# A change to a kernel

A Trainium2 kernel in raw Bass. Each change is traced through the code before it is run; then its result is given, and at the end why.

## The kernel

This version passes the check below. Parts that the changes do not touch are left out, as marked.

~~~python
from contextlib import ExitStack
import concourse.bass as bass
from concourse import mybir
ALU = mybir.AluOpType
ACT = mybir.ActivationFunctionType
F32 = mybir.dt.float32
F32R = mybir.dt.float32r
I32 = mybir.dt.int32
AX = mybir.AxisListType
P = 128
EPS = 1e-5
FAR = 60000.0
# ... lines 13 to 22 left out
def gps_layer(nc, x, src, dst, gnn_w, attn_l, attn_r, wq, wkv, wproj, bproj,
              gate_w, gate_b, w1, b1, w2, b2, out):
    N, D = x.shape
    H, DH = attn_l.shape
    E, _, F = w1.shape
    QH = 8
    QD = D // QH
    KC = D // P
    T, J = 125, 4
    TS = T * J
    NS = N // TS
# ... lines 34 to 39 left out
    NF = F // P
    HW = DH + E
    TW = H * HW + H
    XW = TW + H + E
    MW = D + E
# ... lines 45 to 50 left out
    def sb_in(stack, name, shape, dt=F32):
        return stack.enter_context(nc.sbuf_tensor(name, shape, dt))
    def ps_in(stack, name, shape):
        return stack.enter_context(nc.psum_tensor(name, shape, F32))
    def sem_in(stack, name):
        return stack.enter_context(nc.semaphore(name))
    def tok(t, s, w):
        return t[bass.ds(s * TS, TS), :].rearrange("(p j) w -> p j w", j=J)
# ... lines 59 to 63 left out
    with base:
        def sb(name, shape, dt=F32):
            return sb_in(base, name, shape, dt)
        ident = sb("ident", [P, P])
        mhalf = sb("mhalf", [P, J])
        x_sb = sb("x_sb", [T, 2, J, D])
        wv_t = sb("wv_t", [P, KC, D])
# ... lines 71 to 100 stand in the diff
            st6 = sb1("st6", [T, J, 6])
            mv = sb1("mv", [T, J, 2])
            rstd = sb1("rstd", [T, J])
            xn = sb1("xn", [T, J, D])
            xn_hi = sb1("xn_hi", [T, 2, J, GW], F32R)
# ... lines 106 to 112 stand in the diff
            k_lo = sb1("k_lo", [T, J, D], F32R)
            tab_sb = sb1("tab_sb", [T, 2, J, XW])
            std1 = sb1("std1", [T, 2, J])
            psT = [ps_in(ph, f"psT{c}", [P, 512]) for c in range(KC)]
            psG = [ps_in(ph, f"psG{c}", [P, 512]) for c in range(KC)]
            psR = [ps_in(ph, f"psR{c}", [P, 512]) for c in range(4)]
# ... lines 119 to 141 left out
            s_xn_ready = sem_in(ph, "s_xn_ready")
            s_xnhi_ready = sem_in(ph, "s_xnhi_ready")
            s_xnlo_ready = sem_in(ph, "s_xnlo_ready")
# ... lines 145 to 159 stand in the diff
            s_tab_ready = sem_in(ph, "s_tab_ready")
            s_tab_out0 = sem_in(ph, "s_tab_out0")
            s_tab_out1 = sem_in(ph, "s_tab_out1")
# ... lines 163 to 166 left out
            def _(sp):
# ... lines 168 to 170 left out
                for n, w in enumerate((wq, wkv[0:D, :], wkv[D:2 * D, :], wproj)):
                    sp.dma_start(wqkvp[:, n, :, :], w.rearrange("(c p) i -> p c i", p=P)).then_inc(s_w_in, 16)
                sp.dma_start(wg_raw, gnn_w.rearrange("(c p) o -> p c o", p=P)).then_inc(s_w_in, 16)
                sp.dma_start(gate_in, gate_w.rearrange("(c p) e -> p c e", p=P)).then_inc(s_w_in, 16)
# ... lines 175 to 178 left out
                def step(s, par, h, last, load):
                    if load:
                        sp.wait_ge(s_xn_ready, s + 1)
                        load_x(s + 2, par)
                    sp.wait_ge(s_tab_ready, J * (s + 1))
                    sp.dma_start(tok(table, s, TW), tab_sb[:, par, :, 0:TW]).then_inc(tab_out[par], 16)
                    sp.dma_start(tok(table_l, s, H), tab_sb[:, par, :, TW:TW + H]).then_inc(tab_out[par], 16)
# ... lines 186 to 193 left out
                sp.wait_ge(tab_out[0], 32 * (NS // 2 + 1))
                sp.wait_ge(tab_out[1], 32 * (NS // 2))
                sp.wait_ge(s_empty_out, 16 * (E * ROWS // (P * J)))
            @block.gpsimd
            def _(pool):
# ... lines 199 to 203 left out
                nc.gpsimd.memset(g_pair, 0.0).then_inc(s_prep_set, 1)
# ... lines 205 to 213 left out
                def rstd_of(s):
# ... lines 215 to 217 left out
                    nc.gpsimd.tensor_scalar(rstd[:, :], mv[:, :, 1], EPS, None, ALU.add).then_inc(s_var_ready, 1)
# ... lines 219 to 231 left out
            def _(act):
                def xn_high(s, par):
                    act.wait_ge(s_xn_ready, s + 1)
                    act.activation(xn_hi[:, par, :, 0:D], xn[:, :, :], ACT.Copy).then_inc(s_xnhi_ready, 1)
                act.wait_ge(s_const1, 1)
                xn_high(0, 0)
                for n, o in enumerate((wq_hi, wk_hi, wv_t, wp_t)):
                    act.wait_ge(s_w_t, n + 1)
                    act.activation(o[:, :, 0:D], psR[n][:, :].rearrange("p (c o) -> p c o", c=KC), ACT.Copy)\
                       .then_inc(s_wsplit, 1)
                act.wait_ge(s_prep_mm, 1)
                act.activation(wg_t, psG[1][:, :].rearrange("p (c o) -> p c o", c=KC), ACT.Copy).then_inc(s_wgt, 1)
                act.wait_ge(s_wa, 4)
                act.wait_ge(s_prep, 6)
                act.activation(wx_hi[:, :, :], wx_f[:, :, :], ACT.Copy).then_inc(s_wsplit, 1)
                def step(s, par, h, last):
                    act.wait_ge(s_t_done, s + 1)
# ... lines 249 to 262 stand in the diff
                        act.activation(k_hi[:, 2 * n:2 * n + 2, :], kf[:, n, :, :], ACT.Copy).then_inc(s_khi_done, 1)
                    if not last:
                        act.wait_ge(s_g_done, s)
                        xn_high(s + 1, 1 - par)
                    for j in range(J):
                        act.wait_ge(s_xt_mm, J * s + j + 1)
                        if j == 0:
                            act.wait_ge(tab_out[par], 32 * h)
                            if not (isinstance(s, int) and s < 2):
                                act.wait_ge(s_xl_done, s - 1)
                        act.activation(tab_sb[:, par, j, :], psR[j][0:T, 0:XW], ACT.Copy).then_inc(s_tab_ready, 1)
                over_tiles(act, step, NS)
            @block.vector
            def _(dve):
# ... lines 277 to 300 left out
                def xn_low(s, par):
                    dve.wait_ge(s_xnhi_ready, s + 1)
                    nc.vector.tensor_tensor(xn_lo[:, par, :, 0:D], xn[:, :, :],
                                            xn_hi[:, par, :, 0:D].bitcast(F32), ALU.subtract).then_inc(s_xnlo_ready, 1)
# ... lines 305 to 337 left out
                for n in range(2):
                    dve.wait_ge(s_wa, 2 * n)
                    nc.vector.tensor_tensor(wprod[:, :, :], wg_raw,
                                            attn_bc[:, n:n + 1, :].broadcast_to([P, KC, D]), ALU.mult).then_inc(s_wa, 1)
                    dve.wait_ge(s_wa, 2 * n + 1)
                    nc.vector.tensor_reduce(wx_f[:, :, H * HW + n * H:H * HW + (n + 1) * H],
                                            wprod[:, :, :].rearrange("p c (h d) -> p c h d", h=H),
                                            axis=AX.X, op=ALU.add).then_inc(s_wa, 1)
                dve.wait_ge(s_prep_mm, 3)
                for c in range(KC):
                    nc.vector.tensor_copy(wx_f[:, c, 0:H * HW].rearrange("p (h w) -> p h w", h=H)[:, :, DH:HW],
                                          psG[0][:, 32 + c * H * E:32 + (c + 1) * H * E].rearrange("p (h e) -> p h e", h=H))\
                      .then_inc(s_prep, 1)
                for n, (hi, lo) in enumerate(((wq_hi, wq_lo), (wk_hi, wk_lo))):
                    dve.wait_ge(s_wsplit, n + 1)
                    nc.vector.tensor_tensor(lo[:, :, :], psR[n][:, :].rearrange("p (c o) -> p c o", c=KC),
                                            hi[:, :, :].bitcast(F32), ALU.subtract).then_inc(s_wsplit_lo, 1)
                dve.wait_ge(s_wsplit, 5)
                nc.vector.tensor_tensor(wx_lo[:, :, :], wx_f[:, :, :], wx_hi[:, :, :].bitcast(F32),
                                        ALU.subtract).then_inc(s_wsplit_lo, 1)
                def step(s, par, h, last):
                    for c in range(KC):
                        dve.wait_ge(s_hit_done, KC * s + c + 1)
                        nc.vector.tensor_tensor(xt_lo[:, c, :], psT[c][:, 0:TS], xt_hi[:, c, :].bitcast(F32),
                                                ALU.subtract).then_inc(s_lot_done, 1)
                    if not (isinstance(s, int) and s == 0):
# ... lines 364 to 384 stand in the diff
                        dve.wait_ge(s_khi_done, 2 * s + n + 1)
                        nc.vector.tensor_tensor(k_lo[:, 2 * n:2 * n + 2, :], kf[:, n, :, :],
                                                k_hi[:, 2 * n:2 * n + 2, :].bitcast(F32),
                                                ALU.subtract).then_inc(s_klo_done, 1)
                    if not last:
                        dve.wait_ge(s_g_done, s)
                        xn_low(s + 1, 1 - par)
                over_tiles(dve, step, NS)
                x_logits(NS - 1, 0)
                dve.wait_ge(s_g_done, NS)
                for c in range(KC):
                    nc.vector.tensor_copy(g_sb[:, c, :], psG[c][:, 0:GW]).then_inc(s_g_out, 1)
            @block.tensor
            def _(pe):
# ... lines 399 to 405 stand in the diff
                            ins = nc.tensor.transpose(psT[c][:, j * T:(j + 1) * T], xn[:, j, c * P:(c + 1) * P],
                                                      ident[0:T, 0:T])
# ... lines 408 to 410 left out
                for n in range(4):
                    for oc in range(KC):
                        for ic in range(KC):
                            ins = nc.tensor.transpose(psR[n][:, ic * D + oc * P:ic * D + oc * P + P],
                                                      wqkvp[:, n, oc, ic * P:ic * P + P], ident[:, :])
# ... lines 416 to 434 left out
                for ic in range(KC):
                    for oc in range(KC):
                        at = 32 + ic * H * E + oc * 2 * E
                        ins = nc.tensor.matmul(psG[0][:, at:at + 2 * E], wg_t[:, oc, ic * P:ic * P + P], g_pair,
# ... lines 439 to 442 left out
                def step(s, par, h, last):
                    first = isinstance(s, int) and s == 0
# ... lines 445 to 458 stand in the diff
                            for kc in range(KC):
                                ins = nc.tensor.matmul(psR[2 + j // 2][0:T, (j % 2) * D:(j % 2 + 1) * D],
                                                       xt[:, kc, j * T:(j + 1) * T], wgt[:, kc, :],
                                                       start=n == 0, stop=n == 3 * KC - 1)
                                n += 1
# ... lines 464 to 473 stand in the diff
                                ins = nc.tensor.matmul(psR[j][0:T, 0:XW], xt[:, kc, j * T:(j + 1) * T], wgt[:, kc, :],
                                                       start=n == 0, stop=n == 3 * KC - 1)
# ... lines 476 to 479 left out
                    pe.wait_ge(s_khi_done, 2 * (s + 1))
                    pe.wait_ge(s_klo_done, 2 * (s + 1))
# ... lines 482 to 489 left out
                    ins.then_inc(s_g_done, 1)
                over_tiles(pe, step, NS)
# ... lines 492 to 500 stand in the diff
            den = sb2("den", [P, T])
            inv_den = sb2("inv_den", [P, T])
            mix_w = sb2("mix_w", [P, KC, MW])
            ones_r = sb2("ones_r", [2, T], F32R)
            b_col = sb2("b_col", [P, KC, 2])
            bias_a = sb2("bias_a", [2, MW])
            bias_b = sb2("bias_b", [2, MW])
            bias_ah = sb2("bias_ah", [2, MW], F32R)
            bias_bh = sb2("bias_bh", [2, MW], F32R)
            bias_hl = sb2("bias_hl", [2, MW], F32R)
# ... lines 511 to 517 left out
            seen = sb2("seen", [T, E])
            isrc = sb2("isrc", [T, 2, J], I32)
# ... lines 520 to 534 stand in the diff
            mv = sb2("mvb", [T, J, 2])
            std = sb2("std2", [T, J])
# ... lines 537 to 550 left out
            psB = [ps_in(ph, f"psB{c}", [P, 512]) for c in range(KC)]
            psM = ps_in(ph, "psM", [P, J, 512])
            psD = ps_in(ph, "psD", [P, 512])
# ... lines 554 to 567 left out
            s_dve_setup = sem_in(ph, "s_dve_setup")
            s_gt_mm = sem_in(ph, "s_gt_mm")
            s_gt_sb_done = sem_in(ph, "s_gt_sb_done")
            s_bg_mm = sem_in(ph, "s_bg_mm")
            s_mixw_mm = sem_in(ph, "s_mixw_mm")
# ... lines 573 to 578 stand in the diff
            s_b_mm = sem_in(ph, "s_b_mm")
            s_qp_done = sem_in(ph, "s_qp_done")
# ... lines 581 to 596 left out
            s_slots_ready = sem_in(ph, "s_slots_ready")
            x_in, idx_in = [s_x_in0, s_x_in1], [s_idx_in0, s_idx_in1]
# ... lines 599 to 609 stand in the diff
            @block.sync
            def _(sp):
                def idx(t, s):
                    return t[bass.ds(s * TS, TS)].rearrange("(p j) -> p j", j=J)
# ... lines 614 to 622 left out
                sp.dma_start(gate_bc[:, :], gate_b.rearrange("(a e) -> a e", a=1).partition_broadcast(T))\
                  .then_inc(s_c_in, 16)
# ... lines 625 to 631 stand in the diff
                over_steps(sp, step)
                for par in range(2):
                    n = NS // 2 + (1 - par)
# ... lines 635 to 637 left out
            def _(pool):
                def gather(s, par, n):
                    pool.wait_ge(idx_in[par], 32 * n)
                    passed(pool, s_pool_passed)
                    for j in range(J):
                        pool.indirect_dma_start(out=gl[:, par, j, :], out_offset=None, in_=table_l,
                                                in_offset=bass.IndirectOffsetOnAxis(ap=isrc[:, par, j:j + 1], axis=0))\
# ... lines 645 to 676 left out
                def scatter(s, par):
                    pool.wait_ge(s_slots_ready, s + 1)
                    passed(pool, s_pool_passed)
                    for j in range(J):
                        pool.indirect_dma_start(out=rows, in_=xd[:, par, j, :], in_offset=None,
# ... lines 682 to 700 stand in the diff
                def root(s):
                    act.wait_ge(s_aggr2, J * (s + 1))
                    act.wait_ge(s_rstd2, s)
                    act.activation(std[:, :], mv[:, :, 1], ACT.Sqrt, bias=eps2[:, :]).then_inc(s_std2, 1)
                def logit_exp(s):
# ... lines 706 to 715 stand in the diff
            @block.vector
            def _(dve):
                nc.vector.memset(heads[:, :], 0.0)
                nc.vector.memset(ksum_at[:, :, :, :], 0.0)
                nc.vector.memset(ksum[:, :, :], 0.0).then_inc(s_dve_setup, 1)
                dve.wait_ge(s_dve_setup, 1)
                for b in range(P // QD):
                    mine = slice(b * QD, (b + 1) * QD)
                    nc.vector.memset(heads[mine, mine], 1.0)
# ... lines 725 to 727 left out
                ins.then_inc(s_dve_setup, 1)
                dve.wait_ge(s_dve_setup, 2)
                for c in range(KC):
                    for j in range(J):
                        ins = nc.vector.tensor_copy(
# ... lines 733 to 738 stand in the diff
                def den_of(s):
                    dve.wait_ge(s_d_mm, s + 1)
                    nc.vector.tensor_scalar(den[:, :], psD[:, 0:T], 1e-6, None, ALU.max).then_inc(s_den_max, 1)
# ... lines 742 to 752 stand in the diff
                    nc.vector.tensor_tensor(att[:, :, :], gl[:, par, :, :], gx[:, par, :, H * HW:TW], ALU.add)\
                      .then_inc(s_att, 1)
                    dve.wait_ge(s_att, NATT * s + 1)
                    nc.vector.scalar_tensor_tensor(att2[:, :, :], att[:, :, :], 0.01, att[:, :, :], ALU.mult, ALU.max)\
# ... lines 757 to 760 left out
                    nc.vector.tensor_tensor(att2[:, :, :], att2[:, :, :], wide(atm[:, :], H), ALU.subtract)\
                      .then_inc(s_att, 1)
                def att_sum(s, par):
                    dve.wait_ge(s_att_exp, s + 1)
                    nc.vector.tensor_reduce(atm[:, :], att2[:, :, :], axis=AX.X, op=ALU.add).then_inc(s_att, 1)
# ... lines 766 to 771 left out
                    nc.vector.tensor_tensor(pr[:, :, :, :],
                                            gx[:, par, :, 0:H * HW].rearrange("p j (h w) -> p j h w", h=H),
                                            wide(att2[:, :, :], HW), ALU.mult).then_inc(s_pr, 1)
                    dve.wait_ge(s_pr, NPR * s + 1)
                    nc.vector.tensor_tensor(pr2[:, :, :, :], pr[:, :, 0:2, :], pr[:, :, 2:4, :], ALU.add).then_inc(s_pr, 1)
                    dve.wait_ge(s_pr, NPR * s + 2)
                    nc.vector.tensor_tensor(pr4[:, :, :], pr2[:, :, 0, :], pr2[:, :, 1, :], ALU.add).then_inc(s_pr, 1)
                def base_of(s, par, n):
                    dve.wait_ge(s_pr, NPR * (s + 1))
                    dve.wait_ge(x_in[par], 16 * n)
                    nc.vector.tensor_tensor(xg[:, :, :].rearrange("p j (h d) -> p j h d", h=H),
                                            x_sb[:, par, :, :].rearrange("p j (h d) -> p j h d", h=H),
                                            pr4[:, :, 0:DH].rearrange("p j (a d) -> p j a d", a=1)
                                            .broadcast_to([T, J, H, DH]), ALU.add).then_inc(s_xg_done, 1)
# ... lines 786 to 788 left out
                def rows_of(s, par, h):
# ... lines 790 to 792 left out
                    for n in range(2):
                        dve.wait_ge(s_mix_mm, 2 * s + n + 1)
                        nc.vector.tensor_tensor(xd[:, par, 2 * n:2 * n + 2, 0:D], psM[0:T, 2 * n:2 * n + 2, 0:D],
                                                xg[:, 2 * n:2 * n + 2, :], ALU.add).then_inc(s_x2_ready, 1)
                    dve.wait_ge(s_lb_done, s + 1)
                    nc.vector.tensor_tensor(lg[:, :, :], psM[0:T, :, D:MW], lb[:, :, :], ALU.add).then_inc(s_lg, 1)
# ... lines 799 to 808 left out
                def logits(s):
# ... lines 810 to 813 left out
                    nc.vector.tensor_tensor(lg[:, :, :], lg[:, :, :], wide(rstd[:, :], E), ALU.mult).then_inc(s_lg, 1)
                    dve.wait_ge(s_lg, NLG * s + 2)
                    nc.vector.tensor_tensor(lg[:, :, :], lg[:, :, :], gate_bc[:, :].rearrange("p (a e) -> p a e", a=1)
                                            .broadcast_to([T, J, E]), ALU.add).then_inc(s_lg, 1)
                def choose(s):
# ... lines 819 to 822 left out
                    nc.vector.tensor_tensor(lex[:, :, :], lg[:, :, :], wide(lmax[:, :], E), ALU.subtract).then_inc(s_route, 1)
                    dve.wait_ge(s_route, NROUTE * s + 2)
                    nc.vector.tensor_tensor(eqm[:, :, :], eqm[:, :, :], desc[:, :, :], ALU.mult).then_inc(s_route, 1)
# ... lines 826 to 836 left out
                def place(s, par):
                    dve.wait_ge(s_l_exp, s + 1)
                    nc.vector.tensor_reduce(lsum[:, :], lex[:, :, :], axis=AX.X, op=ALU.add).then_inc(s_route, 1)
                    dve.wait_ge(s_pos_mm, s + 1)
                    nc.vector.tensor_tensor(pos[:, :, :], cum[:, 0:J, :],
                                            psC[0:T, 0:E].rearrange("p (a e) -> p a e", a=1).broadcast_to([T, J, E]),
                                            ALU.add).then_inc(s_route, 1)
                    nc.vector.tensor_tensor(seen[:, :], seen[:, :], cum[:, J, :], ALU.add)
                    dve.wait_ge(s_route, NROUTE * s + 9)
                    nc.vector.tensor_tensor(picked[:, :, :], pos[:, :, :], oh[:, :, :], ALU.mult).then_inc(s_route, 1)
# ... lines 847 to 849 left out
                    nc.vector.tensor_reduce(slotf[:, :], picked[:, :, :], axis=AX.X, op=ALU.add).then_inc(s_route, 1)
# ... lines 851 to 853 left out
                    nc.vector.scalar_tensor_tensor(slots[:, par, :], over[:, :], BIG, slotf[:, :], ALU.mult, ALU.add)\
                      .then_inc(s_slots_ready, 1)
                def step(s, par, h, ahead):
# ... lines 857 to 872 stand in the diff
                dve.wait_ge(s_c_in, 16 * 3)
                dve.wait_ge(s_bg_mm, 2)
                nc.vector.tensor_scalar(bias_a[:, D:MW], psD[0:2, 264:264 + E], ident[0:2, 0:1], None, ALU.mult)
                nc.vector.tensor_scalar(bias_b[:, D:MW], psD[0:2, 264:264 + E], ident[0:2, 1:2], None, ALU.mult)\
                  .then_inc(s_dve_setup, 1)
                dve.wait_ge(s_dve_setup, 5)
                nc.vector.tensor_copy(bias_ah[:, :], bias_a[:, :]).then_inc(s_dve_setup, 1)
                nc.vector.tensor_copy(bias_bh[:, :], bias_b[:, :]).then_inc(s_dve_setup, 1)
                dve.wait_ge(s_dve_setup, 7)
                nc.vector.tensor_tensor(bias_b[:, :], bias_b[:, :], bias_bh[:, :].bitcast(F32), ALU.subtract)\
                  .then_inc(s_dve_setup, 1)
                dve.wait_ge(s_dve_setup, 8)
# ... lines 885 to 891 stand in the diff
                over_steps(dve, step)
            @block.tensor
            def _(pe):
                for c in range(KC):
                    for fc in range(KC):
# ... lines 897 to 919 stand in the diff
                for c in range(KC):
                    ins = nc.tensor.matmul(psD[:, 256 + 2 * c:258 + 2 * c], bias_a[0:1, c * P:(c + 1) * P], ones[0:1, 0:2],
# ... lines 922 to 924 left out
                for fc in range(KC):
                    nc.tensor.matmul(psM[:, KC + fc, 0:MW], ctx_t[:, fc, :], wp_t[:, fc, :], start=True, stop=True)\
                      .then_inc(s_mixw_mm, 1)
                pe.wait_ge(s_dve_setup, 4)
# ... lines 929 to 937 stand in the diff
                                                   start=j == 0, stop=j == J - 1)
                        ins.then_inc(s_b_mm, 1)
                def mix(s):
                    pe.wait_ge(s_qp_done, KC * (s + 1))
                    pe.wait_ge(s_x2_ready, 2 * s)
                    if not (isinstance(s, int) and s == 0):
                        pe.wait_ge(s_lg, NLG * s - 2)
                    for j in range(J):
                        nc.tensor.matmul(psM[0:T, j, 0:MW], ones_r[:, :], bias_hl[:, :], start=True, stop=False)
                        for kc in range(KC):
                            ins = nc.tensor.matmul(psM[0:T, j, 0:MW], qp[:, kc, j * T:(j + 1) * T], mix_w[:, kc, :],
                                                   start=False, stop=kc == KC - 1)
                        if j % 2:
                            ins.then_inc(s_mix_mm, 1)
                def positions(s):
                    pe.wait_ge(s_cum_done, J * (s + 1))
                    pe.wait_ge(s_route, NROUTE * s)
                    nc.tensor.matmul(psC[0:T, 0:E], before[0:T, :], cum[:, J, :], start=True, stop=False)
                    nc.tensor.matmul(psC[0:T, 0:E], ones[0:T, :], seen[:, :], start=False, stop=True)\
# ... lines 957 to 973 stand in the diff
        late.close()
        with ExitStack() as ph, nc.Block() as block:
            def sb3(name, shape, dt=F32):
                return sb_in(ph, name, shape, dt)
# ... lines 978 to 996 left out
            xt_hi = sb3("xt3_hi", [P, 2, KC, TS3], F32R)
            xt_lo = sb3("xt3_lo", [P, 2, KC, TS3], F32R)
# ... lines 999 to 1060 left out
            def _(sp):
# ... lines 1062 to 1066 left out
                def load_x(g, slot):
                    sp.dma_start(xr[:, slot, :, :],
                                 rows[bass.ds(g * TS3, TS3), :].rearrange("(p j) w -> p j w", j=J)).then_inc(xr_in[slot], 16)
# ... lines 1070 to 1091 left out
            def _(pool):
                def scatter(n, par):
# ... lines 1094 to 1096 left out
                    for j in range(J):
                        pool.indirect_dma_start(out=out, in_=o_sb[:, par, j, :], in_offset=None,
                                                out_offset=bass.IndirectOffsetOnAxis(ap=tok_i[:, par, j:j + 1], axis=0),
                                                bounds_check=N - 1, oob_is_err=False).then_inc(sc[par], 16)
# ... lines 1101 to 1107 left out
            def _(act):
# ... lines 1109 to 1112 left out
                def split_w2(f, n):
                    act.wait_ge(s_w_in, 32 * n)
                    act.activation(w2_hi[:, f, :], w2_raw[:, f, :], ACT.Copy).then_inc(s_w2hi, 1)
                def root(g):
                    act.wait_ge(s_aggr, J * (g + 1))
                    act.wait_ge(s_rstd_ready, g)
                    act.activation(std[:, :], mv[:, :, 1], ACT.Sqrt, bias=eps_c[0:T3, :]).then_inc(s_std_ready, 1)
# ... lines 1120 to 1126 left out
                def high_t(g, par):
                    act.wait_ge(s_t_done, g + 1)
                    for c in range(KC):
                        act.activation(xt_hi[:, par, c, :], psX[c][:, 0:TS3], ACT.Copy).then_inc(s_hit, 1)
# ... lines 1131 to 1135 left out
                act.activation(b1_sb[:, :], psY[0][0][:, 0:E * NF], ACT.Copy).then_inc(s_b1_set, 1)
# ... lines 1137 to 1148 left out
                def body(e, last):
                    for st in range(ST):
                        g, par = ST * e + st, st % 2
                        end = last and st == ST - 1
                        for f in range(NF):
# ... lines 1154 to 1158 left out
                            act.activation(h_hi[:, f % 4, :], psH[f % 2][:, 0:TS3], ACT.Relu,
                                           bias=b1_sb[:, bass.ds(e * NF + f, 1)]).then_inc(s_hhi_ready, 1)
                            act.activation(hf[:, f % 4, :], psH[f % 2][:, 0:TS3], ACT.Relu,
                                           bias=b1_sb[:, bass.ds(e * NF + f, 1)]).then_inc(s_hf_ready, 1)
# ... lines 1163 to 1184 left out
            def _(dve):
                nc.vector.memset(eps_c[:, :], EPS).then_inc(s_eps_set, 1)
                def split_w1(f, n):
                    dve.wait_ge(s_w1hi, NF * (n - 1) + f + 1)
                    nc.vector.tensor_tensor(w1_lo[:, :, f * P:(f + 1) * P], w1_raw[:, :, f * P:(f + 1) * P],
                                            w1_hi[:, :, f * P:(f + 1) * P].bitcast(F32), ALU.subtract).then_inc(s_w1lo, 1)
                def split_w2(f, n):
                    dve.wait_ge(s_w2hi, NF * (n - 1) + f + 1)
                    nc.vector.tensor_tensor(w2_lo[:, f, :], w2_raw[:, f, :], w2_hi[:, f, :].bitcast(F32),
                                            ALU.subtract).then_inc(s_w2lo, 1)
# ... lines 1195 to 1209 left out
                def low_t(g, par):
                    for c in range(KC):
                        dve.wait_ge(s_hit, KC * g + c + 1)
                        nc.vector.tensor_tensor(xt_lo[:, par, c, :], psX[c][:, 0:TS3], xt_hi[:, par, c, :].bitcast(F32),
                                                ALU.subtract).then_inc(s_lot, 1)
# ... lines 1215 to 1227 left out
                def finite(n):
# ... lines 1229 to 1232 left out
                    nc.vector.tensor_tensor(yc[:, :, :], top[:, :, :], bottom[:, :, :], ALU.subtract).then_inc(s_yz_done, 1)
# ... lines 1234 to 1244 left out
                def with_bias(n, par, e):
                    dve.wait_ge(s_ys_done, 2 * (n - 1))
                    dve.wait_ge(s_w2_mm, NF * n)
                    for pair in range(2):
                        nc.vector.tensor_tensor(yb[:, 2 * pair:2 * pair + 2, :],
                                                psY[par][pair][0:T3, :].rearrange("p (j d) -> p j d", j=2),
                                                b2_bc[:, bass.ds(e, 1), :].broadcast_to([T3, 2, D]),
                                                ALU.add).then_inc(s_yb_done, 1)
                def body(e, last):
                    for st in range(ST):
# ... lines 1255 to 1257 left out
                        for f in range(NF):
# ... lines 1259 to 1264 left out
                            nc.vector.tensor_tensor(h_lo[:, f % 4, :], hf[:, f % 4, :], h_hi[:, f % 4, :].bitcast(F32),
                                                    ALU.subtract).then_inc(s_hlo_ready, 1)
# ... lines 1267 to 1372 left out
~~~

## The check

Each version is built for the chip and then run in the instruction-level simulator with its race detector on. The run must end, and the outputs must be finite and agree with the reference within bounds. A version can fail by a data race, a semaphore race, a deadlock, NaN or inf, wrong values, a read of memory that it has not written, or a refusal by the build. The simulator fills memory that was never written with NaN and refuses most reads of bytes that still belong to an earlier tile.

## Change 1, to the kernel above

~~~diff
--- before.py
+++ after.py
@@ -71,30 +71,30 @@
         wp_t = sb("wp_t", [P, KC, MW])
         g_sb = sb("g_sb", [P, KC, GW])
         gwc = sb("gwc", [P, KC, E])
+        wq_hi = sb("wq_hi", [P, KC, D], F32R)
+        wq_lo = sb("wq_lo", [P, KC, D], F32R)
         xl_all = sb("xl_all", [T, NS, J, E])
         s_pool_passed = sem_in(base, "s_pool_passed")
         s_dve_passed = sem_in(base, "s_dve_passed")
         s_act_passed = sem_in(base, "s_act_passed")
         late = ExitStack()
-        q_all = sb_in(late, "q_all", [P, KC, N])
+        xt_all = sb_in(late, "xt_all", [P, KC, N])
         with ExitStack() as ph, nc.Block() as block:
             def sb1(name, shape, dt=F32):
                 return sb_in(ph, name, shape, dt)
-            wqkvp = q_all[:, 0, N - 4 * KC * D:N].rearrange("p (n c i) -> p n c i", n=4, c=KC)
-            attn_bc = q_all[:, 1, N - 2 * D:N].rearrange("p (n i) -> p n i", n=2)
-            wprod = q_all[:, 1, N - 4 * D:N - 2 * D].rearrange("p (c i) -> p c i", c=KC)
-            wg_raw = q_all[:, 1, N - 6 * D:N - 4 * D].rearrange("p (c i) -> p c i", c=KC)
-            wg_t = q_all[:, 1, N - 8 * D:N - 6 * D].rearrange("p (c i) -> p c i", c=KC)
-            whole = q_all[:, 1, N - 8 * D - P:N - 8 * D]
-            same_d = q_all[:, 1, N - 8 * D - 2 * P:N - 8 * D - P]
-            by_d = q_all[:, 1, N - 8 * D - 2 * P - DH:N - 8 * D - 2 * P]
-            g_pair = q_all[:, 1, N - 9 * D - 2 * P - 2 * E:N - 9 * D - 2 * P]
-            gate_in = q_all[:, 1, N - 10 * D - 2 * P - KC * E:N - 10 * D - 2 * P].rearrange("p (c e) -> p c e", c=KC)
+            wqkvp = xt_all[:, 0, N - 4 * KC * D:N].rearrange("p (n c i) -> p n c i", n=4, c=KC)
+            attn_bc = xt_all[:, 1, N - 2 * D:N].rearrange("p (n i) -> p n i", n=2)
+            wprod = xt_all[:, 1, N - 4 * D:N - 2 * D].rearrange("p (c i) -> p c i", c=KC)
+            wg_raw = xt_all[:, 1, N - 6 * D:N - 4 * D].rearrange("p (c i) -> p c i", c=KC)
+            wg_t = xt_all[:, 1, N - 8 * D:N - 6 * D].rearrange("p (c i) -> p c i", c=KC)
+            whole = xt_all[:, 1, N - 8 * D - P:N - 8 * D]
+            same_d = xt_all[:, 1, N - 8 * D - 2 * P:N - 8 * D - P]
+            by_d = xt_all[:, 1, N - 8 * D - 2 * P - DH:N - 8 * D - 2 * P]
+            g_pair = xt_all[:, 1, N - 9 * D - 2 * P - 2 * E:N - 9 * D - 2 * P]
+            gate_in = xt_all[:, 1, N - 10 * D - 2 * P - KC * E:N - 10 * D - 2 * P].rearrange("p (c e) -> p c e", c=KC)
             wx_f = sb1("wx_f", [P, KC, XW])
             wx_hi = sb1("wx_hi", [P, KC, XW], F32R)
             wx_lo = sb1("wx_lo", [P, KC, XW], F32R)
-            wq_hi = sb1("wq_hi", [P, KC, D], F32R)
-            wq_lo = sb1("wq_lo", [P, KC, D], F32R)
             wk_hi = sb1("wk_hi", [P, KC, D], F32R)
             wk_lo = sb1("wk_lo", [P, KC, D], F32R)
             empty = sb1("empty", [P, RW])
@@ -106,7 +106,6 @@
             xn_lo = sb1("xn_lo", [T, 2, J, GW], F32R)
             xt_hi = sb1("xt_hi", [P, KC, TS], F32R)
             xt_lo = sb1("xt_lo", [P, KC, TS], F32R)
-            eq = sb1("eq", [P, KC, TS])
             ek = sb1("ek", [T, 2, 2, D])
             kf = sb1("kf", [T, 2, 2, D])
             k_hi = sb1("k_hi", [T, J, D], F32R)
@@ -145,15 +144,12 @@
             s_t_done = sem_in(ph, "s_t_done")
             s_hit_done = sem_in(ph, "s_hit_done")
             s_lot_done = sem_in(ph, "s_lot_done")
-            s_q_mm = sem_in(ph, "s_q_mm")
+            s_xt_kept = sem_in(ph, "s_xt_kept")
             s_k_mm = sem_in(ph, "s_k_mm")
             s_xt_mm = sem_in(ph, "s_xt_mm")
             s_g_done = sem_in(ph, "s_g_done")
-            s_eq_exp = sem_in(ph, "s_eq_exp")
             s_ek_exp = sem_in(ph, "s_ek_exp")
-            s_eq_min = sem_in(ph, "s_eq_min")
-            s_ek_min = sem_in(ph, "s_ek_min")
-            s_q_done = sem_in(ph, "s_q_done")
+            s_k_lin = sem_in(ph, "s_k_lin")
             s_k_done = sem_in(ph, "s_k_done")
             s_khi_done = sem_in(ph, "s_khi_done")
             s_klo_done = sem_in(ph, "s_klo_done")
@@ -249,14 +245,15 @@
                     for c in range(KC):
                         act.activation(xt_hi[:, c, :], psT[c][:, 0:TS], ACT.Copy).then_inc(s_hit_done, 1)
                     for c in range(KC):
-                        act.wait_ge(s_q_mm, KC * s + c + 1)
-                        act.wait_ge(s_q_done, KC * s)
-                        act.activation(eq[:, c, :], psR[c][:, 0:TS], ACT.Exp).then_inc(s_eq_exp, 1)
+                        act.activation(xt_all[:, c, bass.ds(s * TS, TS)], psT[c][:, 0:TS], ACT.Copy).then_inc(s_xt_kept, 1)
                     for n in range(2):
                         act.wait_ge(s_k_mm, 2 * s + n + 1)
                         act.wait_ge(s_k_done, 2 * s)
                         act.activation(ek[:, n, :, :], psR[2 + n][0:T, :].rearrange("p (j o) -> p j o", j=2),
                                        ACT.Exp).then_inc(s_ek_exp, 1)
+                        act.wait_ge(s_klo_done, 2 * s)
+                        act.activation(kf[:, n, :, :], psR[2 + n][0:T, :].rearrange("p (j o) -> p j o", j=2),
+                                       ACT.Identity, bias=1.0).then_inc(s_k_lin, 1)
                     for n in range(2):
                         act.wait_ge(s_k_done, 2 * s + n + 1)
                         act.wait_ge(s_g_done, s)
@@ -364,21 +361,11 @@
                         x_logits(s - 1, 1 - par)
                     if not last:
                         stats(s + 1, 1 - par, h + par)
-                    for c in range(KC):
-                        dve.wait_ge(s_eq_exp, KC * s + c + 1)
-                        nc.vector.tensor_scalar(eq[:, c, :], eq[:, c, :], 1.0, None, ALU.min).then_inc(s_eq_min, 1)
-                        dve.wait_ge(s_eq_min, KC * s + c + 1)
-                        nc.vector.scalar_tensor_tensor(q_all[:, c, bass.ds(s * TS, TS)], psR[c][:, 0:TS], 1.0,
-                                                       eq[:, c, :], ALU.add, ALU.max).then_inc(s_q_done, 1)
                     for n in range(2):
                         dve.wait_ge(s_ek_exp, 2 * s + n + 1)
-                        nc.vector.tensor_scalar(ek[:, n, :, :], ek[:, n, :, :], 1.0, None, ALU.min).then_inc(s_ek_min, 1)
-                        dve.wait_ge(s_ek_min, 2 * s + n + 1)
-                        dve.wait_ge(s_khi_done, 2 * s)
-                        dve.wait_ge(s_klo_done, 2 * s)
-                        nc.vector.scalar_tensor_tensor(kf[:, n, :, :],
-                                                       psR[2 + n][0:T, :].rearrange("p (j o) -> p j o", j=2), 1.0,
-                                                       ek[:, n, :, :], ALU.add, ALU.max).then_inc(s_k_done, 1)
+                        dve.wait_ge(s_k_lin, 2 * s + n + 1)
+                        nc.vector.scalar_tensor_tensor(kf[:, n, :, :], ek[:, n, :, :], 1.0, kf[:, n, :, :],
+                                                       ALU.min, ALU.max).then_inc(s_k_done, 1)
                     if not last:
                         norm(s + 1, 1 - par)
                     for n in range(2):
@@ -399,7 +386,7 @@
                 pe.wait_ge(s_ident1, 1)
                 def transposes(s):
                     pe.wait_ge(s_xn_ready, s + 1)
-                    pe.wait_ge(s_hit_done, KC * s)
+                    pe.wait_ge(s_xt_kept, KC * s)
                     pe.wait_ge(s_lot_done, KC * s)
                     for c in range(KC):
                         for j in range(J):
@@ -445,14 +432,6 @@
                     pe.wait_ge(s_hit_done, KC * (s + 1))
                     pe.wait_ge(s_lot_done, KC * (s + 1))
                     pe.wait_ge(s_tab_ready, J * s)
-                    for c in range(KC):
-                        n = 0
-                        for wgt, xt in ((wq_hi, xt_hi), (wq_lo, xt_hi), (wq_hi, xt_lo)):
-                            for kc in range(KC):
-                                ins = nc.tensor.matmul(psR[c][:, 0:TS], wgt[:, kc, c * P:(c + 1) * P], xt[:, kc, :],
-                                                       start=n == 0, stop=n == 3 * KC - 1)
-                                n += 1
-                        ins.then_inc(s_q_mm, 1)
                     for j in range(J):
                         n = 0
                         for xt, wgt in ((xt_hi, wk_hi), (xt_hi, wk_lo), (xt_lo, wk_hi)):
@@ -464,10 +443,8 @@
                         if j % 2:
                             ins.then_inc(s_k_mm, 1)
                     for j in range(J):
-                        if j < KC:
-                            pe.wait_ge(s_q_done, KC * s + j + 1)
-                        else:
-                            pe.wait_ge(s_k_done, 2 * s + j - KC + 1)
+                        if j >= 2:
+                            pe.wait_ge(s_k_lin, 2 * s + j - 1)
                         n = 0
                         for xt, wgt in ((xt_hi, wx_hi), (xt_hi, wx_lo), (xt_lo, wx_hi)):
                             for kc in range(KC):
@@ -492,9 +469,6 @@
         with ExitStack() as ph, nc.Block() as block:
             def sb2(name, shape, dt=F32):
                 return sb_in(ph, name, shape, dt)
-            heads = sb2("heads", [P, P])
-            gt_sb = sb2("gt_sb", [P, KC, D])
-            ctx_t = sb2("ctx_t", [P, KC, P])
             ksum = sb2("ksum", [P, KC, QH])
             ksum_at = sb2("ksum_at", [P, KC, J, P])
             spread_at = sb2("spread_at", [P, J, KC, P])
@@ -520,15 +494,23 @@
             idst = sb2("idst", [T, 2, J], I32)
             gx = sb2("gx", [T, 2, J, TW])
             gl = sb2("gl", [T, 2, J, H])
+            xh = sb2("xh", [P, KC, TS], F32R)
+            xlo = sb2("xlo", [P, KC, TS], F32R)
+            eq = sb2("eq", [P, KC, TS])
+            q_t = sb2("q_t", [P, 2, KC, TS])
             qp = sb2("qp", [P, KC, TS])
             att = sb2("att", [T, J, H])
             att2 = sb2("att2", [T, J, H])
             atm = sb2("atm", [T, J])
             ati = sb2("ati", [T, J])
             pr = sb2("pr", [T, J, H, HW])
-            pr2 = sb2("pr2", [T, J, 2, HW])
-            pr4 = sb2("pr4", [T, J, HW])
-            xg = sb2("xg", [T, J, D])
+            pr2 = pr[:, :, 0:2, :]
+            pr4 = pr[:, :, 0, :]
+            room = sb2("room", [P, J * D])
+            xg = room[0:T, :].rearrange("p (j d) -> p j d", j=J)
+            gt_sb = room[:, 0:KC * D].rearrange("p (c d) -> p c d", c=KC)
+            ctx_t = room[:, KC * D:KC * D + KC * P].rearrange("p (c d) -> p c d", c=KC)
+            heads = room[:, KC * (D + P):KC * (D + P) + P]
             lb = sb2("lb", [T, J, E])
             xd = sb2("xd", [T, 2, J, RW])
             st6 = sb2("st6b", [T, J, 6])
@@ -573,6 +555,11 @@
             s_mixw_set = sem_in(ph, "s_mixw_set")
             s_ctx_mm = sem_in(ph, "s_ctx_mm")
             s_ctx_done = sem_in(ph, "s_ctx_done")
+            s_xh = sem_in(ph, "s_xh")
+            s_xlo = sem_in(ph, "s_xlo")
+            s_q_mm = sem_in(ph, "s_q_mm")
+            s_q_lin = sem_in(ph, "s_q_lin")
+            s_q_done = sem_in(ph, "s_q_done")
             s_d_mm = sem_in(ph, "s_d_mm")
             s_den_max = sem_in(ph, "s_den_max")
             s_den_inv = sem_in(ph, "s_den_inv")
@@ -599,11 +586,11 @@
             gat, x_out, scat = [s_gat0, s_gat1], [s_x_out0, s_x_out1], [s_scat0, s_scat1]
             NATT, NPR, NLG, NROUTE = 7, 3, 3, 12
             def over_steps(eng, step):
-                step(0, 0, 0, 2)
-                step(1, 1, 0, 2)
+                step(0, 0, 0, 3)
+                step(1, 1, 0, 3)
                 with eng.Fori(1, (NS - 3) // 2) as i:
-                    step(2 * i, 0, i, 2)
-                    step(2 * i + 1, 1, i, 2)
+                    step(2 * i, 0, i, 3)
+                    step(2 * i + 1, 1, i, 3)
                 step(NS - 3, 0, (NS - 3) // 2, 2)
                 step(NS - 2, 1, (NS - 3) // 2, 1)
                 step(NS - 1, 0, NS // 2, 0)
@@ -625,7 +612,7 @@
                 def step(s, par, h, ahead):
                     sp.wait_ge(s_x2_ready, 2 * (s + 1))
                     sp.dma_start(tok(out, s, D), xd[:, par, :, 0:D]).then_inc(x_out[par], 16)
-                    if ahead == 2:
+                    if ahead >= 2:
                         sp.wait_ge(s_xg_done, s + 1)
                         sp.wait_ge(gat[par], 32 * J * (h + 1))
                         load(s + 2, par)
@@ -682,19 +669,25 @@
                                                 out_offset=bass.IndirectOffsetOnAxis(ap=slots[:, par, j:j + 1], axis=0),
                                                 bounds_check=E * ROWS - 1, oob_is_err=False).then_inc(scat[par], 16)
                 def step(s, par, h, ahead):
-                    if ahead == 2:
+                    if ahead >= 2:
                         pool.wait_ge(s_pr, NPR * s + 1)
                         gather(s + 2, par, h + 2)
                     scatter(s, par)
                 over_steps(pool, step)
             @block.scalar
             def _(act):
-                for c in range(KC):
-                    act.wait_ge(s_gt_mm, KC)
-                    act.activation(gt_sb[:, c, :], psB[c][:, 0:D], ACT.Copy).then_inc(s_gt_sb_done, 1)
-                for c in range(KC):
-                    act.wait_ge(s_mixw_mm, KC)
-                    act.activation(mix_w[:, c, :], psM[:, KC + c, 0:MW], ACT.Copy).then_inc(s_mixw_set, 1)
+                def x_high(s):
+                    act.wait_ge(s_q_mm, KC * s)
+                    act.activation(xh[:, :, :], xt_all[:, :, bass.ds(s * TS, TS)], ACT.Copy).then_inc(s_xh, 1)
+                def q_parts(s, par):
+                    for c in range(KC):
+                        act.wait_ge(s_q_mm, KC * s + c + 1)
+                        act.wait_ge(s_q_done, KC * s)
+                        act.activation(eq[:, c, :], psB[c][:, 0:TS], ACT.Exp)
+                        if not (isinstance(s, int) and s < 2):
+                            act.wait_ge(s_d_mm, s - 1)
+                            act.wait_ge(s_qp_done, KC * (s - 1))
+                        act.activation(q_t[:, par, c, :], psB[c][:, 0:TS], ACT.Identity, bias=1.0).then_inc(s_q_lin, 1)
                 def att_exp(s):
                     act.wait_ge(s_att, NATT * s + 4)
                     act.activation(att2[:, :, :], att2[:, :, :], ACT.Exp).then_inc(s_att_exp, 1)
@@ -706,10 +699,25 @@
                     act.wait_ge(s_route, NROUTE * s + 3)
                     act.activation(lex[:, :, :], lex[:, :, :], ACT.Exp).then_inc(s_l_exp, 1)
                 def step(s, par, h, ahead):
+                    if ahead > 1:
+                        q_parts(s + 2, par)
                     root(s)
                     logit_exp(s)
+                    if ahead > 2:
+                        x_high(s + 3)
                     if ahead > 0:
                         att_exp(s + 1)
+                for c in range(KC):
+                    act.wait_ge(s_gt_mm, KC)
+                    act.activation(gt_sb[:, c, :], psB[c][:, 0:D], ACT.Copy).then_inc(s_gt_sb_done, 1)
+                x_high(0)
+                q_parts(0, 0)
+                x_high(1)
+                q_parts(1, 1)
+                x_high(2)
+                for c in range(KC):
+                    act.wait_ge(s_mixw_mm, KC)
+                    act.activation(mix_w[:, c, :], psM[:, KC + c, 0:MW], ACT.Copy).then_inc(s_mixw_set, 1)
                 act.wait_ge(s_c_set, 2)
                 att_exp(0)
                 over_steps(act, step)
@@ -733,6 +741,9 @@
                             ksum_at[:, c, j, j * (P // J):(j + 1) * (P // J)].rearrange("p (a h) -> p a h", h=QH),
                             ksum[:, c, :].rearrange("p (a h) -> p a h", a=1).broadcast_to([P, P // J // QH, QH]))
                 ins.then_inc(s_dve_setup, 1)
+                dve.wait_ge(s_xh, 1)
+                nc.vector.tensor_tensor(xlo[:, :, :], xt_all[:, :, 0:TS], xh[:, :, :].bitcast(F32), ALU.subtract)\
+                  .then_inc(s_xlo, 1)
                 for c in range(KC):
                     dve.wait_ge(s_ctx_mm, KC)
                     nc.vector.tensor_tensor(ctx_t[:, c, :], psM[:, c, 0:P], heads[:, :], ALU.mult).then_inc(s_ctx_done, 1)
@@ -742,11 +753,21 @@
                     dve.wait_ge(s_den_max, s + 1)
                     dve.wait_ge(s_b_mm, KC * s)
                     nc.vector.reciprocal(inv_den[:, :], den[:, :]).then_inc(s_den_inv, 1)
-                def q_scaled(s):
+                def x_low(s):
+                    dve.wait_ge(s_xh, s + 1)
+                    dve.wait_ge(s_q_mm, KC * s)
+                    nc.vector.tensor_tensor(xlo[:, :, :], xt_all[:, :, bass.ds(s * TS, TS)], xh[:, :, :].bitcast(F32),
+                                            ALU.subtract).then_inc(s_xlo, 1)
+                def q_make(s, par):
+                    for c in range(KC):
+                        dve.wait_ge(s_q_lin, KC * s + c + 1)
+                        nc.vector.scalar_tensor_tensor(q_t[:, par, c, :], eq[:, c, :], 1.0, q_t[:, par, c, :],
+                                                       ALU.min, ALU.max).then_inc(s_q_done, 1)
+                def q_scaled(s, par):
                     dve.wait_ge(s_mix_mm, 2 * s)
                     for c in range(KC):
                         dve.wait_ge(s_b_mm, KC * s + c + 1)
-                        nc.vector.tensor_tensor(qp[:, c, :], psB[c][:, 0:TS], q_all[:, c, bass.ds(s * TS, TS)], ALU.mult)\
+                        nc.vector.tensor_tensor(qp[:, c, :], psB[c][:, 0:TS], q_t[:, par, c, :], ALU.mult)\
                           .then_inc(s_qp_done, 1)
                 def att_scores(s, par, n):
                     dve.wait_ge(gat[par], 32 * J * n)
@@ -857,16 +878,25 @@
                     rows_of(s, par, h)
                     if ahead > 0:
                         den_of(s + 1)
+                    if ahead > 1:
+                        q_make(s + 2, par)
                     logits(s)
                     choose(s)
                     if ahead > 0:
-                        q_scaled(s + 1)
+                        q_scaled(s + 1, 1 - par)
                     place(s, par)
                     if ahead > 0:
                         att_scores(s + 1, 1 - par, h + par + 1)
+                    if ahead > 2:
+                        x_low(s + 3)
+                    if ahead > 0:
                         att_sum(s + 1, 1 - par)
                         base_of(s + 1, 1 - par, h + par + 1)
+                q_make(0, 0)
+                x_low(1)
                 den_of(0)
+                q_make(1, 1)
+                x_low(2)
                 dve.wait_ge(s_bg_mm, 1)
                 nc.vector.tensor_copy(b_col[:, :, :], psD[:, 256:256 + 2 * KC].rearrange("p (c n) -> p c n", c=KC))\
                   .then_inc(s_dve_setup, 1)
@@ -885,7 +915,7 @@
                 nc.vector.tensor_tensor(bias_hl[:, :], bias_b[:, :], bias_ah[:, :].bitcast(F32), ALU.add)
                 dve.wait_ge(s_c_set, 3)
                 nc.vector.tensor_copy(ones_r[:, :], ones[0:2, :]).then_inc(s_dve_setup, 1)
-                q_scaled(0)
+                q_scaled(0, 0)
                 att_scores(0, 0, 1)
                 att_sum(0, 0)
                 base_of(0, 0, 1)
@@ -897,23 +927,40 @@
                         ins = nc.tensor.transpose(psB[c][:, fc * P:(fc + 1) * P], g_sb[:, fc, c * P:(c + 1) * P],
                                                   ident[:, :])
                     ins.then_inc(s_gt_mm, 1)
-                def q_ksum(s):
+                def q_mm(s):
+                    pe.wait_ge(s_xh, s + 1)
+                    pe.wait_ge(s_xlo, s + 1)
+                    if not (isinstance(s, int) and s < 2):
+                        pe.wait_ge(s_qp_done, KC * (s - 1))
+                    for c in range(KC):
+                        n = 0
+                        for w, xt in ((wq_hi, xh), (wq_lo, xh), (wq_hi, xlo)):
+                            for kc in range(KC):
+                                ins = nc.tensor.matmul(psB[c][:, 0:TS], w[:, kc, c * P:(c + 1) * P], xt[:, kc, :],
+                                                       start=n == 0, stop=n == 3 * KC - 1)
+                                n += 1
+                        ins.then_inc(s_q_mm, 1)
+                def q_ksum(s, par):
+                    pe.wait_ge(s_q_done, KC * (s + 1))
                     pe.wait_ge(s_den_max, s)
                     n = 0
                     for j in range(J):
                         for c in range(KC):
-                            ins = nc.tensor.matmul(psD[:, 0:T], ksum_at[:, c, j, :], q_all[:, c, bass.ds(s * TS + j * T, T)],
+                            ins = nc.tensor.matmul(psD[:, 0:T], ksum_at[:, c, j, :], q_t[:, par, c, j * T:(j + 1) * T],
                                                    start=n == 0, stop=n == J * KC - 1)
                             n += 1
                     ins.then_inc(s_d_mm, 1)
-                pe.wait_ge(s_dve_setup, 3)
-                q_ksum(0)
                 pe.wait_ge(s_gt_sb_done, KC)
                 for ec in range(KC):
                     for cc in range(KC):
                         ins = nc.tensor.matmul(psM[:, ec, 0:P], wv_t[:, cc, ec * P:(ec + 1) * P],
                                                gt_sb[:, cc, ec * P:(ec + 1) * P], start=cc == 0, stop=cc == KC - 1)
                     ins.then_inc(s_ctx_mm, 1)
+                q_mm(0)
+                pe.wait_ge(s_q_lin, KC)
+                q_mm(1)
+                pe.wait_ge(s_dve_setup, 3)
+                q_ksum(0, 0)
                 pe.wait_ge(s_c_in, 16 * 3)
                 pe.wait_ge(s_c_set, 2)
                 pe.wait_ge(s_den_max, 1)
@@ -929,9 +976,10 @@
                 for c in range(KC):
                     ins = nc.tensor.matmul(psD[0:2, 264:264 + E], b_col[:, c, :], gwc[:, c, :], start=c == 0, stop=c == KC - 1)
                 ins.then_inc(s_bg_mm, 1)
-                def den_spread(s):
+                def den_spread(s, made):
                     pe.wait_ge(s_den_inv, s + 1)
                     pe.wait_ge(s_qp_done, KC * s)
+                    pe.wait_ge(s_q_lin, KC * made)
                     for c in range(KC):
                         for j in range(J):
                             ins = nc.tensor.matmul(psB[c][:, j * T:(j + 1) * T], spread_at[:, j, c, :], inv_den[:, :],
@@ -957,17 +1005,20 @@
                       .then_inc(s_pos_mm, 1)
                 def step(s, par, h, ahead):
                     if ahead > 0:
-                        den_spread(s + 1)
+                        den_spread(s + 1, s + 3 if ahead > 1 else NS)
                     positions(s)
                     if ahead > 0:
                         mix(s + 1)
                     if ahead > 1:
-                        q_ksum(s + 2)
+                        q_ksum(s + 2, par)
+                    if ahead > 2:
+                        q_mm(s + 3)
                 pe.wait_ge(s_c_set, 3)
-                den_spread(0)
+                den_spread(0, 2)
                 pe.wait_ge(s_mixw_set, KC)
                 pe.wait_ge(s_dve_setup, 9)
-                q_ksum(1)
+                q_ksum(1, 1)
+                q_mm(2)
                 mix(0)
                 over_steps(pe, step)
         late.close()
~~~

### Trace

1. Hunks in order.
   - Allocation: `wq_hi`/`wq_lo` move to the base scope. `q_all` becomes `xt_all` and the weight views alias it. Phase 1 loses `eq`.
   - Semaphores: phase 1 gains `s_xt_kept` and `s_k_lin`, and loses the `s_q_*`, `s_eq_*` and `s_ek_min` ones.
   - ACT phase 1: copies psT to `xt_all`, and writes `kf` = psR[2+n]+1 by Identity.
   - DVE phase 1: drops q; `kf` = max(min(ek,1),kf).
   - PE phase 1: transposes wait `s_xt_kept`; the q matmuls go; table matmuls wait `s_k_lin` for j>=2.
   - Phase 2 buffers: `xh`, `xlo`, `eq`, `q_t` are new; `pr2`/`pr4` become views of `pr`; `xg`, `gt_sb`, `ctx_t`, `heads` become views of `room`.
   - Phase 2 engines: `ahead` reaches 3; ACT gains `x_high`/`q_parts`, DVE `x_low`/`q_make`, PE `q_mm`, and `den_spread` takes `made`.

2. Shapes. psR holds KC*D in 512 columns with D=KC*128, so KC=2 and D=256. `TS`=500 and J=4. `room` is 1024 wide: `gt_sb` 0:512, `ctx_t` 512:768, `heads` 768:896. All fit.

3. Phase 1 psT. ACT reads psT[c] twice, and `pe.wait_ge(s_xt_kept, KC * s)` plus `s_lot_done` hold the next transposes. `s_xt_kept` follows both `xt_hi` copies in the ACT queue, which is FIFO, so dropping the `s_hit_done` wait is sound.
   Can ACT's `xt_all` copy and DVE's `xt_lo` subtract read one psT bank together? DVE waits only `s_hit_done`, so nothing orders the two reads. The Trainium skill's PSUM page counts read against read, ScalarE with VectorE, as a collision on the chip. As a data hazard there is none, since both only read. Whether the simulator reports read pairs is not shown. This stays open as a risk.

4. psR in phase 1. Table matmuls j=0,1 write psR[0], psR[1]. Only earlier table reads touch them now, and `pe.wait_ge(s_tab_ready, J * s)` covers those. For j=2 and 3 the waits are 2s+1 and 2s+2 on `s_k_lin`, whose ACT instruction follows the Exp read of the same bank. At s=0 psR[0..3] held weight transposes; the wait for the splits falls in lines left out, before the step. The retained k matmuls need the same split weights.

5. `ek` and `kf`. ACT overwrites `ek` after `s_k_done` 2s and `kf` after `s_klo_done` 2s. That `s_klo_done` wait covers ACT's own `k_hi` reads too, since DVE's low parts waited `s_khi_done`. DVE waits `s_ek_exp` and `s_k_lin`, then computes max(min(ek,1), k+1), equal to the old formula. Its in-place output matches in1 element for element. Does waiting on `s_klo_done` make a cycle? At step s it needs DVE's step s-1 low parts, which need only `s_khi_done` from ACT's step s-1. No cycle.

6. `xt_all` aliases. Step 0 writes columns 0:500; the views lie at the tail, from N-2048 in row 0 and about N-2832 in row 1. ACT has waited `s_w_t`, `s_wa` 4 and `s_prep` 6, and each step's `s_k_done` follows DVE's setup reads. Late tiles overwrite dead weights. `wq_hi`/`wq_lo` no longer live in phase scope, so phase 2 reads the phase-1 values.

7. Phase 2 start, by hand. PE: G transposes, `s_gt_sb_done` 2, ctx matmuls, `q_mm(0)` needing xh=1 and xlo=1. ACT `x_high(0)` waits q_mm>=0; DVE's early `xlo` waits `s_xh` 1 and comes before the `s_ctx_mm` wait, so it is supplied. q_mm=2; `q_parts(0)` gives q_lin=2; `x_high(1)` passes at q_mm 2.
   DVE `q_make(0,0)` gives q_done=2, and `x_low(1)` gives xlo=2. PE waits q_lin 2, then `q_mm(1)` makes q_mm=4. `q_ksum(0)` has q_done 2, and `den_of(0)` follows. `q_parts(1)` gives q_lin=4, `q_make(1,1)` q_done=4, `x_high(2)` and `x_low(2)` pass at q_mm 4. ACT then reaches `mix_w`, and PE its mixw matmuls. `den_spread(0, 2)` waits q_lin 4: met. `q_mm(2)` waits qp_done 2, supplied by `q_scaled(0,0)` once dve_setup reaches 9 and b_mm reaches 2. No cycle.

8. Middle step s=4. ACT `q_parts(6)` needs q_mm 13 and 14, issued by PE at the end of step 3, and d_mm>=5, qp_done>=10, both from tile 4. PE `den_spread(5, 7)` needs q_lin 14, just supplied. DVE `q_make(6)` precedes `logits(4)`; ACT runs `q_parts` before `root`, so neither blocks the other. `x_high(7)` needs q_mm 14. `x_low(7)` comes before `att_sum(5)`, and ACT reaches `att_exp(5)` without needing xlo. `q_mm(7)` needs qp_done 12, tile 5, done by `q_scaled(5)`. It closes.

9. End. s=NS-4 has ahead 3 and makes x_high/x_low/q_mm of NS-1. s=NS-3 has ahead 2: `q_parts(NS-1)` brings q_lin to 2*NS, matching `made`=NS. s=NS-2 uses `NS` for `made`. Counts agree.

10. psB reuse. `den_spread(s+1)` overwrites `q_mm(s+2)` only after its q_lin, and `q_mm(s+3)` waits qp_done KC*(s+2). ACT and DVE reads of psB are separated by these. `xh` is rewritten after q_mm KC*s, and that q_mm required the xlo that read `xh`. `eq` waits q_done; it carries no increment, but the following Identity in FIFO order does. `q_t[par]` waits both readers of tile s-2: `s_d_mm` s-1 and `s_qp_done` KC*(s-1).

11. `room`. Could `xg` at `base_of(0)` overwrite `ctx_t` while PE reads it? DVE has waited `s_bg_mm` 2, signalled by a matmul issued after the mixw matmuls, and matmuls complete in order. `gt_sb` is read earlier still, and DVE's own reads of `heads` are covered by the same `s_bg_mm` wait, since PE waited `s_ctx_done` before the mixw matmuls. `pr2` writes over its in0 exactly, `pr4` likewise, with `s_pr` waits between; `pr[2:4]` is not needed afterwards. `base_of` waits NPR*(s+1) as before.

12. Legality. `bias=1.0` on Identity takes an immediate bias, which the Trainium skill allows for an ACTIVATE. `q_mm` streams 500 columns into one bank with F32R operands written as F32R.
    Space: phase 1 shrinks by 4000 bytes. Phase 2 gains 4096+20000 and gives back 3584 plus the old `pr2` and `pr4`. N is not printed, so the total cannot be formed.

13. Weighing. Synchronisation, values and first writes close everywhere followed. Left are the unordered psT reads by ACT and DVE, which matter only if read pairs are reported, and the unseen space total. The riskiest new access is `q_t[:, par, c, :]`, closed by `act.wait_ge(s_qp_done, KC * (s - 1))` with `s_d_mm`. A pass is expected, with a bank conflict as the main alternative.

Verdict before the run: it passes the check (chance of passing: 66 in 100).

### Result

The version failed with a data race.

~~~text
PsumBankConflict: PSUM bank conflict (core 0): DVE READ(psT0) and the earlier Activation READ(psT0) both use PSUM bank 0, partitions 0-31, and nothing orders them: the earlier instruction is Activation instruction #10 and engine DVE is only synchronized with Activation instructions through #8.
Prior Instruction I-238 : ACT Activation out=[dt.float32@xt_all_set:[[25000, 128], [1, 500]]] in=[dt.float32@psT0_set:[[512, 128], [1, 500]], 0, 1, 0] func=ActivationFunctionType.Copy  update:S[s_xt_kept]++1
Current Instruction I-539 : DVE TensorTensor wait:S[s_hit_done]>=1 out=[dt.float32r@xt_lo_set:[[1000, 128], [1, 500]]] in=[dt.float32@psT0_set:[[512, 128], [1, 500]], dt.float32@xt_hi_set:[[1000, 128], [1, 500]]] op=AluOpType.subtract  update:S[s_lot_done]++1
~~~

## Trying a fix

Step 3 left this open: Activation instruction #10 is the `xt_all` copy of psT0, while DVE's `xt_lo` subtract, waiting `s_hit_done>=1`, is ordered only through #8. DVE needs a wait on `s_xt_kept` for the same c; no other printed pair has this slip.

~~~diff
--- before.py
+++ after.py
@@ -356,4 +356,5 @@
                     for c in range(KC):
                         dve.wait_ge(s_hit_done, KC * s + c + 1)
+                        dve.wait_ge(s_xt_kept, KC * s + c + 1)
                         nc.vector.tensor_tensor(xt_lo[:, c, :], psT[c][:, 0:TS], xt_hi[:, c, :].bitcast(F32),
                                                 ALU.subtract).then_inc(s_lot_done, 1)
~~~

At count KC * s + c + 1 both ACT reads of psT[c] are over, and the next transposes already wait for `s_lot_done`, so each bank has one reader at a time. ACT's copies wait for nothing from this DVE loop in the same step, so no cycle arises. The first run reached the simulator, which makes a space refusal unlikely. What remains is a second fault hidden behind the first, most likely in the phase 2 counts or in a left-out line. Chance of passing: 84 in 100.

The patched version passed the check.

The run confirms that the added `s_xt_kept` wait removes the bank conflict and that nothing else in the check fails; the patched version was not run on a chip. The patch cures the fault and keeps the whole change. VectorE's first subtract can no longer run beside ScalarE's `xt_hi` copy of psT[1]; it may still run beside the `xt_all` copy of psT[1], which is in another bank. The retained `s_hit_done` wait is now implied. ScalarE's `xt_all` copy could instead wait for `s_lot_done`; that form was not run.

## Why change 1 failed

The deciding rule is on the Trainium skill's PSUM page: two engines may not use one bank and quadrant at once, read against read included. Before the change the only printed ScalarE read of psT[c] was the one that raises `s_hit_done`, so the old wait covered it. Overlapping reads would harm a chip too: the page reports status 1004 and wrong data for ScalarE read against VectorE read.

The trace in hindsight. Step 3 had the exact pair, then went wrong at "As a data hazard there is none, since both only read". Its next sentence, "Whether the simulator reports read pairs is not shown", was true of the text, but it left as a risk what the page already called a fault with wrong data. Step 13 was then false where it said that the reads "matter only if read pairs are reported", since they collide on a chip whether or not a tool reports them, and it put a certain missing order below a pass.

Step 4 named no printed wait for the k matmuls' split weights; it rests on left-out lines. Step 11 holds: `s_bg_mm` 2 covers the reads of `ctx_t`, as matmuls complete in order. Step 12 left the space total open. The first run had already reached the simulator, so the build had accepted the allocation. The patched version passes, so no second fault showed behind the first.

To carry over. When a change adds an access to a PSUM bank and quadrant that another engine also uses, look for the waits that order the two accesses, even when both only read, because read against read in one bank and quadrant is a collision too.
